# A change to a kernel

A Trainium2 kernel in raw Bass. Each change is traced through the code before it is run; then its result is given, and at the end why.

## The inputs

From the reference program:

~~~python
kernel_name = 'mk_hybrid_d1_jaxref_r8_d144c7'
~~~

The reference program's inputs, by name, type and shape:

~~~text
L0_attn_a_x: float32 [4, 1024, 128]
L0_attn_a_ln1_w: float32 [128]
L0_attn_a_ln1_b: float32 [128]
L0_attn_a_ln2_w: float32 [128]
L0_attn_a_ln2_b: float32 [128]
L0_attn_a_time_decay: float32 [128]
L0_attn_a_time_first: float32 [128]
L0_attn_a_tmk: float32 [128]
L0_attn_a_tmv: float32 [128]
L0_attn_a_tmr: float32 [128]
L0_attn_a_att_kw: float32 [128, 128]
L0_attn_a_att_vw: float32 [128, 128]
L0_attn_a_att_rw: float32 [128, 128]
L0_attn_a_att_ow: float32 [128, 128]
L0_attn_a_f_tmk: float32 [128]
L0_attn_a_f_tmr: float32 [128]
L0_attn_a_f_kw: float32 [512, 128]
L0_attn_a_f_rw: float32 [128, 128]
L0_attn_a_f_vw: float32 [128, 512]
L0_attn_b_Wq: float32 [128, 128]
L0_attn_b_bq: float32 [128]
L0_attn_b_Wk: float32 [128, 128]
L0_attn_b_bk: float32 [128]
L0_attn_b_Wv: float32 [128, 128]
L0_attn_b_bv: float32 [128]
L0_attn_b_Wo: float32 [128, 128]
L0_attn_b_bo: float32 [128]
L0_attn_b_gamma: float32 [128]
L0_attn_b_beta: float32 [128]
L0_attn_b_rel_bias: float32 [16, 32, 32]
L0_ffn_gate: float32 [128, 8]
L0_ffn_W1: float32 [8, 128, 256]
L0_ffn_b1: float32 [8, 256]
L0_ffn_W2: float32 [8, 256, 128]
L0_ffn_b2: float32 [8, 128]
~~~

## The kernel

This version passes the check below. Parts that the changes do not touch are left out, as marked.

~~~python
from contextlib import ExitStack
import numpy as np
import concourse.bass as bass
from concourse import mybir
F32 = mybir.dt.float32
BF16 = mybir.dt.bfloat16
F32R = mybir.dt.float32r
ALU = mybir.AluOpType
ACT = mybir.ActivationFunctionType
AX = mybir.AxisListType
P = 128
B, T, C = 4, 1024, 128
N = B * T
CH = 512
NCH = N // CH
NBLK = N // P
FB = 4
E, HB = 8, 2
# ... lines 19 to 21 left out
SW = 17
# ... lines 23 to 47 left out
class Steps:
    def __init__(self, sem, names):
        self.sem, self.names = sem, names
    def start(self, eng):
        eng.sem_inc(self.sem, len(self.names))
    def at(self, name, it):
        return it * len(self.names) + (self.names.index(name) + 1)
    def wait(self, eng, name, it):
        eng.wait_ge(self.sem, self.at(name, it))
def build(nc, x, w, out):
    with ExitStack() as ctx:
        def sb(name, shape, dt=F32):
            return ctx.enter_context(nc.sbuf_tensor(name, shape, dt))
        def sem(name):
            return ctx.enter_context(nc.semaphore(name))
        bank = [ctx.enter_context(nc.psum_tensor(f"bank{i}", [P, CH], F32)) for i in range(3)]
        psum_pair = [ctx.enter_context(nc.psum_tensor(f"pair{i}", [P, 2, CH], F32)) for i in range(2)]
        bank += [psum_pair[0][:, 0, :], psum_pair[0][:, 1, :], psum_pair[1][:, 0, :], psum_pair[1][:, 1, :]]
        bank.append(ctx.enter_context(nc.psum_tensor("bank7", [P, CH], F32)))
        bank = [b if i in (3, 4, 5, 6) else b[:, :] for i, b in enumerate(bank)]
        X = sb("X", [P, N])
        H = sb("H", [P, B * (T + 1) + CH + 1])
        centre = sb("centre", [P, P])
        mean_at = sb("mean_at", [P, 31 + NCH])
        parts_at = sb("parts_at", [P, 2])
        ident = sb("ident", [P, P])
        ident16 = sb("ident16", [P, P], BF16)
        pick = sb("pick", [P, NBLK], BF16)
        pick_e = sb("pick_e", [P, E], BF16)
        tie = sb("tie", [P, E])
        mask = sb("mask", [P, CH])
        mask_t = sb("mask_t", [P, P], BF16)
        vecs = sb("vecs", [P, 15])
# ... lines 81 to 89 stand in the diff
        ln_scratch = sb("ln_scratch", [P, 4, CH])
        with ExitStack() as room:
            HG_HI, HG_LO = (room.enter_context(nc.sbuf_tensor(name, [P, 4, HB, CH], F32R))
                            for name in ("gated_hi", "gated_lo"))
        XC = sb("XC", [P, N])
        XP = sb("XP", [P, N])
        with ExitStack() as room:
            w1_hi, w1_lo = (room.enter_context(nc.sbuf_tensor(name, [P, E, HB * P], F32R))
                            for name in ("w1_hi", "w1_lo"))
            w2_hi, w2_lo = (room.enter_context(nc.sbuf_tensor(name, [P, E, HB, P], F32R))
# ... lines 100 to 102 left out
        OPERANDS = 4 * E * HB * P + 2 * (N + CH)
        ARENA = 30 * 1024
        arena = sb("arena", [P, ARENA])
        used = [0]
        def cut(*dims, dt=F32):
            n = int(np.prod(dims))
# ... lines 109 to 111 left out
            assert used[0] <= ARENA, used
# ... lines 113 to 120 left out
        progs = {k: [] for k in ("pe", "dve", "act", "pool", "sp")}
        def vec(i):
            return vecs[:, i:i + 1]
        def col(t, a, n=CH):
            return t[:, bass.ds(a, n)]
        s_x = [sem(f"x_batch{i}_loaded") for i in range(B)]
# ... lines 127 to 133 stand in the diff
        n_const = 16 * len(consts)
        waits_met = {e.engine: sem(f"waits_met_{n}") for n, e in (("dve", nc.vector), ("pool", nc.gpsimd))}
        def apart(e):
            e.sem_inc(waits_met[e.engine], 1)
        def load_sp(sp):
            for c in range(4):
                sp.dma_start(X[:, c * T:(c + 1) * T], x[:, c * T:(c + 1) * T]).then_inc(s_x[c], 16)
            for dst, src in consts:
                sp.dma_start(dst, src).then_inc(s_const, 16)
        def load_act(act):
            for dst, src in first_consts:
                act.dma_start(dst, src).then_inc(s_first, 16)
# ... lines 146 to 157 stand in the diff
        def layer_norm(tag, src, keep_first, double, affine, shifted, pe_first, dve_first, wait_src=None):
            cent = sem(f"{tag}_centred")
            copied = sem(f"{tag}_copied")
            squared = sem(f"{tag}_squared")
# ... lines 162 to 175 stand in the diff
                pe_first(e)
                for c in range(NCH + 1):
                    if c < NCH:
                        if c >= 2:
                            e.wait_ge(copied, c - 1)
                        if wait_src:
                            wait_src(e, c)
                        e.matmul(bank[c % 2], centre[:, :], src[:, c * CH:(c + 1) * CH],
                                 start=True, stop=True).then_inc(cent, 1)
                    if c >= 1:
                        e.wait_ge(squared, c)
                        for g in range(4):
                            m = e.matmul(PV[32 * g:32 * g + 32], mean_at[:, NCH - c:NCH - c + 32],
                                         SQ[(c - 1) % 2][:, g * P:(g + 1) * P], start=(c == 1), stop=(c == NCH),
                                         skip_group_check=True)
# ... lines 191 to 197 stand in the diff
                        for i in range(4):
                            m = e.matmul(bank[3 + 2 * (c % 2) + s][:, i * P:(i + 1) * P],
                                         pick[:, 4 * c + i:4 * c + i + 1].to_broadcast([P, P]),
                                         rp[:, s, :], start=True, stop=True)
                    m.then_inc(spread, 1)
            def dve(e):
                dve_first(e)
                for c in range(NCH):
# ... lines 206 to 208 left out
                def step(ins):
                    n[0] += 1
                    ins.then_inc(dchain, 1)
                    e.wait_ge(dchain, n[0])
                e.wait_ge(summed, NCH)
# ... lines 214 to 216 left out
                step(e.tensor_scalar(ve, PV, EPS, None, ALU.add))
                e.wait_ge(rooted, 1)
                step(e.reciprocal(r1, sd))
                if double:
                    step(e.tensor_tensor(t1, PV, r1, ALU.mult))
                    step(e.tensor_tensor(t1, t1, r1, ALU.mult))
                    step(e.tensor_scalar(t1, t1, EPS, None, ALU.add))
                    e.wait_ge(rooted, 2)
                    step(e.reciprocal(r2, sd))
                    step(e.tensor_tensor(r12, r1, r2, ALU.mult))
                parts = [r12] if double else [r1]
                if keep_first:
                    parts.append(r1)
                for s, r in enumerate(parts):
                    a, q = rp[:, s, :], lr[:, s, :]
                    step(e.tensor_copy(a, r))
                    step(e.scalar_tensor_tensor(out=q, in0=a, scalar=parts_at[:, 0:1], in1=r,
                                                op0=ALU.mult, op1=ALU.add))
# ... lines 235 to 243 stand in the diff
                    hc = H[:, hcol(c):hcol(c) + CH]
                    if affine:
                        if c >= 2:
                            e.wait_ge(done, c - 1)
                        hc = TMP[c % 2]
                    ins = e.tensor_tensor(hc, xc, bank[3 + 2 * (c % 2)], ALU.mult)
                    ins.then_inc(normed, 1)
                    if keep_first:
                        e.tensor_tensor(XP[:, c * CH:(c + 1) * CH], xc, bank[4 + 2 * (c % 2)],
                                        ALU.mult).then_inc(normed, 1)
            def act(e):
                for c in range(NCH):
# ... lines 256 to 259 left out
                e.wait_ge(dchain, 1)
                e.activation(var[1][:, :], var[0][:, :], ACT.Sqrt).then_inc(rooted, 1)
                if double:
                    e.wait_ge(dchain, 5)
                    e.activation(var[1][:, :], var[3][:, :], ACT.Sqrt).then_inc(rooted, 1)
                if affine:
                    for c in range(NCH):
                        e.wait_ge(normed, scales * c + 1)
                        e.activation(H[:, hcol(c):hcol(c) + CH], TMP[c % 2], ACT.Identity,
                                     scale=vec(affine[0]), bias=vec(affine[1])).then_inc(done, 1)
# ... lines 270 to 272 left out
            if affine:
                return lambda e, c: e.wait_ge(done, c)
            return lambda e, c: e.wait_ge(normed, scales * c)
        def time_mix():
# ... lines 277 to 285 left out
            G1, G3, PM = [[cut(CH), cut(CH)] for _ in range(3)]
            NUM, DN, RW = G1, G3, PM
# ... lines 288 to 301 left out
            def f_pool(e):
                pool.start(e)
                with e.Fori(1, B + 1) as it:
                    for c in range(2):
                        dve.wait(e, f"m{c}", it)
                        act.wait(e, f"ex{c}", it - 1)
                        e.tensor_tensor(EA[c][:, 2, :], PP[:, c * CH:(c + 1) * CH], PM[c],
                                        ALU.subtract).then_inc(pool.sem, 1)
                    for c in range(2):
                        act.wait(e, f"ex{c}", it)
                        dve.wait(e, f"bb{c}", it)
                        e.tensor_tensor(G3[c], EX[c][:, 2, :], BB[:, c * CH:(c + 1) * CH],
                                        ALU.mult).then_inc(pool.sem, 1)
                        pool.wait(e, f"h{c}", it)
                        e.tensor_tensor(G3[c], G3[c], EX[c][:, 3, :], ALU.add).then_inc(pool.sem, 1)
                        e.tensor_tensor(G1[c], EX[c][:, 2, :], AA[:, c * CH:(c + 1) * CH],
                                        ALU.mult).then_inc(pool.sem, 1)
            def f_act(e):
# ... lines 320 to 322 left out
                with e.Fori(1, B + 1) as it:
# ... lines 324 to 335 left out
            def f_pe(e):
                e.wait_ge(ready, 3)
                def kvr_of(c, first):
                    for m in range(3):
                        for half in range(2):
                            last = e.matmul(bank[3 * c + m], wm[:, m, half, :], col(H, first - half),
                                            start=(half == 0), stop=(half == 1))
                    last.then_inc(kvr, 1)
                kvr_of(0, 1)
                kvr_of(1, 1 + CH)
                def body(it, last):
                    if not last:
# ... lines 348 to 357 left out
                with e.Fori(1, B) as it:
                    body(it, False)
                body(B, True)
            def f_dve(e):
# ... lines 362 to 366 left out
                e.tensor_scalar(mix1, vecs[:, TMK:TMR + 1], -1.0, 1.0, ALU.mult, ALU.add).then_inc(ready, 1)
                e.wait_ge(ready, 2)
                for m in range(3):
                    e.tensor_scalar(wm[:, m, 0, :], wts[:, m, :], vecs[:, TMK + m:TMK + m + 1], None, ALU.mult)
                    last = e.tensor_scalar(wm[:, m, 1, :], wts[:, m, :], mix1[:, m:m + 1], None, ALU.mult)
                last.then_inc(ready, 1)
                e.tensor_scalar(negw, negw, -1.0, None, ALU.mult).then_inc(ready, 1)
# ... lines 374 to 378 left out
                def add(c, it):
                    e.wait_ge(owd, it * 2 + (c - 1))
                    xp = col(XP, it * T - T + c * CH)
                    e.tensor_tensor(xp, bank[6 + c], xp, ALU.add).then_inc(tm_added, 1)
                def body(it, first):
# ... lines 384 to 407 left out
                    for c in range(2):
                        act.wait(e, f"ex{c}", it)
# ... lines 410 to 429 left out
                    def rw(c):
                        w_(f"ns{c}")
                        inc(e.tensor_tensor(RW[c], NUM[c], DN[c], ALU.mult))
# ... lines 433 to 441 left out
                with e.Fori(2, B + 1) as it:
                    body(it, False)
                add(0, B)
                add(1, B)
            for k, f in (("sp", f_sp), ("pool", f_pool), ("act", f_act), ("pe", f_pe), ("dve", f_dve)):
# ... lines 447 to 450 left out
        def channel_mix(wait_h):
            wk, wr, wv = cut(FB * P), cut(P), cut(FB, P)
            mix1 = cut(2)
            TK, TR, XK, XR = [[cut(CH), cut(CH)] for _ in range(4)]
            R = [cut(FB, CH), cut(FB, CH)]
            Q = [cut(FB, CH), cut(FB, CH)]
# ... lines 457 to 461 left out
            hidden = sem("cm_hidden_done")
# ... lines 463 to 471 left out
            def f_pe(e):
                e.sem_inc(hidden, 6)
                e.wait_ge(load, 48)
                with e.Fori(1, B + 1) as it:
                    for c in range(2):
                        mixed.wait(e, f"xr{c}", it)
                        for m in range(FB):
                            if m % 2 == 0:
                                act.wait(e, ("ra", "rb")[m // 2] + str(1 - c), it - 1 if c == 0 else it)
                            last = e.matmul(psum_pair[m // 2][:, m % 2, :], wk[:, m * P:(m + 1) * P], XK[c],
                                            start=True, stop=True)
                            if m % 2:
                                last.then_inc(hidden, 1)
                        act.wait(e, f"sg{c}", it - 1)
                        e.matmul(bank[c], wr, XR[c], start=True, stop=True).then_inc(hidden, 1)
                    for c in range(2):
# ... lines 488 to 490 left out
                        for m in range(FB):
                            last = e.matmul(bank[(2, 7)[c]], wv[:, m, :], Q[c][:, m, :],
                                            start=(m == 0), stop=(m == FB - 1))
                        last.then_inc(out_d, 1)
            def f_act(e):
                act.start(e)
                with e.Fori(1, B + 1) as it:
                    for c in range(2):
                        for k in range(2):
                            e.wait_ge(hidden, it * 6 + (3 * c + k + 1))
# ... lines 501 to 504 left out
                        e.wait_ge(hidden, it * 6 + (3 * c + 3))
                        dve.wait(e, f"kv{c}", it - 1)
                        e.activation(SR[c], bank[c], ACT.Sigmoid).then_inc(act.sem, 1)
            def f_pool(e):
                tm_done(e)
                pool.start(e)
                with e.Fori(1, B + 1) as it:
                    for c in range(2):
                        at = it * T + (c * CH - T)
                        dve.wait(e, f"xa{c}", it - 1)
                        e.tensor_tensor(XS[c], col(X, at), col(XP, at), ALU.add).then_inc(pool.sem, 1)
                    for c in range(2):
                        act.wait(e, f"rb{c}", it)
                        e.tensor_tensor(Q[c][:, 2:4, :], R[c][:, 2:4, :], R[c][:, 2:4, :],
                                        ALU.mult).then_inc(pool.sem, 1)
            def f_dve(e):
                wait_h(e, NCH)
                e.tensor_scalar(mix1, vecs[:, FTMK:FTMR + 1], -1.0, 1.0, ALU.mult, ALU.add).then_inc(ready, 1)
# ... lines 523 to 525 left out
                def mixes(it):
                    for c in range(2):
                        at = it * (T + 1) + (c * CH - T)
                        e.wait_ge(hidden, it * 6 - 3 + 3 * c)
                        for t, m in ((TK, 0), (TR, 1)):
                            e.tensor_scalar(t[c], col(H, at - 1), mix1[:, m:m + 1], None, ALU.mult)\
                                .then_inc(mixed.sem, 1)
                        mixed.wait(e, f"tk{c}", it)
                        e.scalar_tensor_tensor(out=XK[c], in0=col(H, at), scalar=vec(FTMK), in1=TK[c],
                                               op0=ALU.mult, op1=ALU.add).then_inc(mixed.sem, 1)
                        mixed.wait(e, f"tr{c}", it)
                        e.scalar_tensor_tensor(out=XR[c], in0=col(H, at), scalar=vec(FTMR), in1=TR[c],
                                               op0=ALU.mult, op1=ALU.add).then_inc(mixed.sem, 1)
                def body(it, last):
                    for c in range(2):
                        act.wait(e, f"ra{c}", it)
                        e.tensor_tensor(Q[c][:, 0:2, :], R[c][:, 0:2, :], R[c][:, 0:2, :], ALU.mult)\
                            .then_inc(dve.sem, 1)
                    if not last:
                        mixes(it + 1)
                    for c in range(2):
                        at = it * T + (c * CH - T)
                        e.wait_ge(out_d, it * 2 + (c - 1))
                        act.wait(e, f"sg{c}", it)
                        e.tensor_tensor(KV[c], bank[(2, 7)[c]], SR[c], ALU.mult).then_inc(dve.sem, 1)
                        dve.wait(e, f"kv{c}", it)
                        pool.wait(e, f"xs{c}", it)
                        e.tensor_tensor(col(X, at), KV[c], XS[c], ALU.add).then_inc(dve.sem, 1)
                mixes(1)
                with e.Fori(1, B) as it:
                    body(it, False)
                body(B, True)
            for k, f in (("sp", f_sp), ("pool", f_pool), ("act", f_act), ("pe", f_pe), ("dve", f_dve)):
                progs[k].append(f)
            return dve
        def experts(tag, before, wait_h, last_stage):
            used[0] = OPERANDS
            w1, w2 = cut(E, HB * P), cut(E, HB, P)
            gw = cut(32)
# ... lines 565 to 570 stand in the diff
            G3 = arena[:, r0:r0 + NBLK * P // 2].bitcast(BF16).rearrange("p (b n) -> p b n", b=NBLK)
            LP, PA, KA, O1, O2 = (cut(NBLK, E) for _ in range(5))
            m1, m2, m3 = cut(NBLK), cut(NBLK), cut(NBLK)
            load = sem(f"{tag}_weights")
            zero = sem(f"{tag}_zeroed")
            logit = sem(f"{tag}_logits")
            lt_in = sem(f"{tag}_logits_in_sbuf")
            lg_turned = sem(f"{tag}_logits_turned")
            lg_in = sem(f"{tag}_logits_token_major")
            chain = sem(f"{tag}_gate_chain")
            expd = sem(f"{tag}_gate_exp")
# ... lines 582 to 587 stand in the diff
            added = sem(f"{tag}_added")
            AHEAD, Y_AHEAD = 2, 4
            LEAD = 3
            hi_done = sem(f"{tag}_hidden_hi")
            lo_done = sem(f"{tag}_hidden_lo")
# ... lines 593 to 596 left out
            def f_sp(e):
                before(e)
                for dst, src in ((gw[:, 0:E], w["gate"]), (w1, w["W1"]), (w2, w["W2"])):
                    e.dma_start(dst, src).then_inc(load, 16)
                if last_stage:
                    stored = sem("stored")
                    with e.Fori(1, NCH + 1) as it:
                        e.wait_ge(added, it + AHEAD)
                        e.dma_start(out[:, bass.ds(it * CH - CH, CH)], col(X, it * CH - CH)).then_inc(stored, 16)
                    e.wait_ge(stored, 16 * NCH)
            def f_pool(e):
                before(e)
                e.memset(gw[:, E:32], 0.0)
                e.memset(GT[:, N:N + CH], 0.0)
                e.memset(G3, 0.0).then_inc(zero, 1)
# ... lines 612 to 614 left out
                e.tensor_tensor(w1_lo[:], w1, w1_hi[:].bitcast(F32), ALU.subtract).then_inc(w_split, 1)
                for c in range(NCH):
                    r = slice(c * CH, (c + 1) * CH)
                    e.wait_ge(hi_in, c + 1)
                    e.tensor_tensor(h_lo[:, r], H[:, r], h_hi[:, r].bitcast(F32), ALU.subtract).then_inc(in_split, 1)
                e.wait_ge(w_hi, 2)
                e.tensor_tensor(w2_lo[:], w2, w2_hi[:].bitcast(F32), ALU.subtract).then_inc(w_split, 1)
# ... lines 622 to 624 left out
            def f_pe(e):
                def hidden(s, at, ex):
                    for k in range(HB):
                        ks = slice(k * P, (k + 1) * P)
                        e.matmul(psum_pair[s][:, k, :], w1_hi[:, ex, ks], col(h_hi, at), start=True, stop=False)
# ... lines 630 to 638 stand in the diff
                    for g in range(4):
                        c = 4 * half + g
                        wait_h(e, c + 1)
                        m = e.matmul(lt_bank[half][32 * g:32 * g + 32], gw, H[:, c * CH:(c + 1) * CH],
                                     start=True, stop=True)
                    m.then_inc(logit, 1)
                for half in range(2):
                    e.wait_ge(lt_in, half + 1)
                    for k in range(4):
                        m = e.transpose(lg_bank[half][:, k * P:(k + 1) * P], LT[half][:, k * P:(k + 1) * P], ident[:, :])
# ... lines 649 to 656 stand in the diff
                        e.wait_ge(turned_s, q - 1)
# ... lines 658 to 690 stand in the diff
                                hi, lo = HG_HI[:, ex % 4, k, :], HG_LO[:, ex % 4, k, :]
                                e.matmul(yb, w2_hi[:, ex, k, :], hi, start=False, stop=False)
                                e.matmul(yb, w2_hi[:, ex, k, :], lo, start=False, stop=False)
                                m = e.matmul(yb, w2_lo[:, ex, k, :], hi, start=False,
                                             stop=(ex == E - 1 and k == HB - 1))
                            m.then_inc(y_done, 1)
            def f_act(e):
# ... lines 698 to 700 left out
                def hi_of_input(half):
                    for c in range(4 * half, 4 * half + 4):
                        wait_h(e, c + 1)
                        r = slice(c * CH, (c + 1) * CH)
# ... lines 705 to 708 left out
                def token_major(half):
                    e.wait_ge(lg_turned, half + 1)
                    src = lg_bank[half].rearrange("p (k g r) -> p g k r", k=4, g=4)[:, :, :, 0:E]
# ... lines 712 to 714 left out
                logits_in(0)
                hi_of_input(1)
                logits_in(1)
                token_major(0)
                token_major(1)
# ... lines 720 to 726 stand in the diff
                    for k in range(HB):
                        ins = e.activation(R[ex % 2][:, k, :], psum_pair[ex % 2][:, k, :], ACT.Relu,
                                           bias=b1[:, ex * HB + k:ex * HB + k + 1])
                    ins.then_inc(relu_d, 1)
                relu(0, 0)
                with e.Fori(1, NCH // 2 + 1) as it:
                    for cc in range(2):
                        for ex in range(E):
                            s = it * 2 * E + ((cc - 2) * E + ex)
                            relu(s + 1, (ex + 1) % E)
# ... lines 737 to 743 stand in the diff
                    n[0] += 1
                    ins.then_inc(chain, 1)
                    if dep:
                        e.wait_ge(chain, n[0])
                e.wait_ge(load, n_load)
                if tag == "f1":
                    e.wait_ge(s_b2, 96)
                    b2c = sem("b2_chain")
                    cnt = [0]
                    def st(ins):
# ... lines 754 to 764 stand in the diff
                e.wait_ge(lg_in, 2)
                step(e.tensor_reduce(m1, lg, AX.X, ALU.max))
                step(e.tensor_tensor(LP, lg, over(m1), ALU.subtract))
                e.wait_ge(expd, 1)
                step(e.tensor_reduce(m1, PA, AX.X, ALU.max))
                step(e.tensor_tensor(KA, PA, over(m1), ALU.is_ge))
                step(e.tensor_tensor(KA, KA, tie_b, ALU.mult))
                step(e.tensor_reduce(m2, KA, AX.X, ALU.max))
                step(e.tensor_tensor(O1, KA, over(m2), ALU.is_equal))
                step(e.scalar_tensor_tensor(out=LP, in0=O1, scalar=-2.0, in1=PA, op0=ALU.mult, op1=ALU.add))
                step(e.tensor_reduce(m1, LP, AX.X, ALU.max))
                step(e.tensor_tensor(KA, LP, over(m1), ALU.is_ge))
                step(e.tensor_tensor(KA, KA, tie_b, ALU.mult))
                step(e.tensor_reduce(m2, KA, AX.X, ALU.max))
                step(e.tensor_tensor(O2, KA, over(m2), ALU.is_equal))
                step(e.tensor_tensor(O1, O1, O2, ALU.add))
                step(e.tensor_tensor(PA, PA, O1, ALU.mult))
                step(e.tensor_reduce(m3, PA, AX.X, ALU.add))
                step(e.reciprocal(m1, m3))
                step(e.tensor_tensor(PA, PA, over(m1), ALU.mult))
                e.wait_ge(zero, 1)
                step(e.tensor_copy(G3[:, :, 0:E], PA))
                step(e.tensor_tensor(KA, PA, G3[:, :, 0:E], ALU.subtract))
# ... lines 788 to 793 stand in the diff
                    e.tensor_copy(GT[:, q * CH:(q + 1) * CH], turn[q % 2][:, 0:CH]).then_inc(turned_s, 1)
# ... lines 795 to 802 stand in the diff
                                    bank[1 + ex % 2].unsqueeze(1).to_broadcast([P, HB, CH]),
                                    ALU.mult).then_inc(gated, 1)
                def add(chunk, cc):
                    e.wait_ge(y_done, (chunk + 1) * E + Y_AHEAD)
                    xc = col(X, chunk * CH)
                    e.tensor_tensor(xc, bank[(0, 7)[cc]], xc, ALU.add).then_inc(added, 1)
                def body(it, first):
# ... lines 810 to 823 stand in the diff
                add(NCH - 1, 1)
# ... lines 825 to 830 stand in the diff
            return lambda e: e.wait_ge(added, NCH + AHEAD)
        scr_q = nc.dram_tensor("scratch_q_parts", (B, 3, 2, P, CH), BF16, kind="Internal").ap()
        scr_k = nc.dram_tensor("scratch_k_parts", (B, 3, P, T), BF16, kind="Internal").ap()
        scr_v = nc.dram_tensor("scratch_values", (B, HG, P, VG), F32, kind="Internal").ap()
        scr_rel = nc.dram_tensor("scratch_bias_parts", (HG, 3, HG, S, T), BF16, kind="Internal").ap()
        scr_max = nc.dram_tensor("scratch_max_parts", (HG, 3, HG * 8, P), BF16, kind="Internal").ap()
        def attention(before, wait_h):
# ... lines 838 to 851 left out
            QF, KF, QR, KR = (XC[:, i * T:(i + 1) * T] for i in range(4))
            half_ = 3 * T // 2
            Q3, K3 = ([m.bitcast(BF16).rearrange("p (a n) -> p a n", a=3) for m in (XP[:, at:at + half_], cut(half_))]
                      for at in (0, half_))
# ... lines 856 to 892 left out
            def step(hg, with_max, before_=None):
                ev, left = [], list(ITEMS) if with_max else []
                for i in range(NP_):
                    for half in range(2):
                        t = 2 * i + half
                        ev.append(("scores", t, hg, 0))
                        if before_:
                            ev += ending(t, *before_)
                        for _ in range(SPREAD[t]):
                            if left:
                                ev.append(("piece", left.pop(0), hg, 0))
                    if i >= 1:
                        ev.append(("pv", i - 1, hg, 0))
                    if i == HALF_END[0] + 2:
                        ev.append(("turn_out", 0, hg, 0))
                return ev + [("piece", p, hg, 0) for p in left]
# ... lines 909 to 922 left out
            def batch(last):
                first = step(0, True, (HG - 1, -1))
                cut_at = first.index(("scores", HEAD_T, 0, 0))
                rest = first[cut_at:]
                for hg in range(1, HG):
                    rest += step(hg, not last or hg < 2, (hg - 1, 0))
                    if last and hg == HG - 1:
# ... lines 930 to 944 left out
            assert n_body == IPB
# ... lines 946 to 952 left out
            def over_batches(eng, head, body):
                head()
                with eng.Fori(1, B) as it:
                    body(it, False)
                body(B, True)
            def load_slot(e, b, hg):
                bs = bass.ds(b, 1)
                rows = slice(hg * 32, (hg + 1) * 32)
                def move(dst, src):
                    e.dma_start(dst, src).then_inc(slot_ld[hg], 16)
                for part, row, reps in ((0, 0, 3), (1, 3 * D, 2), (2, 5 * D, 1)):
# ... lines 964 to 977 left out
            def send_maxima(e, n, slot, par):
# ... lines 979 to 981 left out
                rows = scr_max[slot].rearrange("t r i -> t (r i)")
                e.dma_start(QL[MAX0:ROWS, slot].rearrange("p a j n -> p (a j n)"), rows).then_inc(nm_loaded[slot], 16)
# ... lines 984 to 989 left out
            def f_sp(e):
# ... lines 991 to 1001 left out
                def load_grid(hg):
                    e.wait_ge(rel_st[hg % 2], 16 * (hg // 2) + 16)
                    for p in range(3):
                        rows = slice(REL0 + p * SW, REL0 + (p + 1) * SW)
# ... lines 1006 to 1019 left out
                for st, n in ((stored[0], 32), (stored[1], 32), (v_stored, 16)):
                    e.sem_inc(st, n)
# ... lines 1022 to 1028 left out
                for st, n in ((stored[0], 64), (stored[1], 64), (v_stored, 48)):
                    e.wait_ge(st, n)
# ... lines 1031 to 1047 left out
            def f_pool(e):
# ... lines 1049 to 1051 left out
                def split_maxima(n, par, after):
# ... lines 1053 to 1056 left out
                    e.tensor_scalar(N3[par][0:32, 0, :], NF[0:32], 1.0, None, ALU.mult).then_inc(nm_chain, 1)
                    e.wait_ge(nm_chain, n * 3 + 1)
                    e.tensor_tensor(NR[0:32], NF[0:32], N3[par][0:32, 0, :], ALU.subtract).then_inc(nm_chain, 1)
                    e.wait_ge(nm_chain, n * 3 + 2)
                    apart(e)
                    e.tensor_scalar(N3[par][0:32, 1, :], NR[0:32], 1.0, None, ALU.mult).then_inc(nm_chain, 1)
# ... lines 1063 to 1072 left out
            def f_act(e):
# ... lines 1074 to 1110 left out
                e.sem_inc(exp_done, 2)
                e.sem_inc(os_done, 1)
                def turned(it, hg, half, last=False):
# ... lines 1114 to 1116 left out
                def copy_out(it, hg, half, last=False):
                    e.wait_ge(pv_done, it * 40 + (10 * hg + HALF_END[half] + 1 + NPB - 40))
                    e.wait_ge(ring_ready, turned(it, hg - 1, half, last and hg > 1) if hg else turned(it, HG - 1, half) - IPB)
# ... lines 1120 to 1144 left out
            def f_pe(e):
# ... lines 1146 to 1155 left out
                wait_h(e, NCH)
# ... lines 1157 to 1198 left out
                e.sem_inc(pv_done, NPB)
# ... lines 1200 to 1263 left out
            def f_dve(e):
                for hg in range(HG):
                    full, rest_, parts = ((QF, QR, Q3), (KF, KR, K3))[hg % 2]
                    parts = parts[0]
# ... lines 1268 to 1270 left out
                    e.tensor_copy(parts[:, 0, :], full).then_inc(rel_ch, 1)
                    e.wait_ge(rel_ch, 4 * hg + 1)
                    e.tensor_tensor(rest_, full, parts[:, 0, :], ALU.subtract).then_inc(rel_ch, 1)
                    e.wait_ge(rel_ch, 4 * hg + 2)
                    e.tensor_copy(parts[:, 1, :], rest_).then_inc(rel_ch, 1)
                    e.wait_ge(rel_ch, 4 * hg + 3)
                    e.tensor_tensor(parts[:, 2, :], rest_, parts[:, 1, :], ALU.subtract).then_inc(rel_ch, 1)
                dve_s.start(e)
                for st in rel_st:
                    e.wait_ge(st, 16 * HG // 2)
                with e.Fori(1, B // 2 + 1) as it2:
                    for bb in range(2):
# ... lines 1283 to 1289 left out
                        e.tensor_tensor(QR, QF, Q3[bb][:, 0, :], ALU.subtract).then_inc(dve_s.sem, 1)
                        dve_s.wait(e, "k1", it)
                        e.tensor_tensor(KR, KF, K3[bb][:, 0, :], ALU.subtract).then_inc(dve_s.sem, 1)
# ... lines 1293 to 1297 left out
                        e.tensor_tensor(Q3[bb][:, 2, :], QR, Q3[bb][:, 1, :], ALU.subtract).then_inc(dve_s.sem, 1)
                        dve_s.wait(e, "k2", it)
                        e.tensor_tensor(K3[bb][:, 2, :], KR, K3[bb][:, 1, :], ALU.subtract).then_inc(dve_s.sem, 1)
                def item(pieces, par, bk, no):
                    for i, (j, qb, _, n, diag, c0) in enumerate(pieces):
                        src = bk[:, c0:c0 + n]
                        if diag:
                            apart(e)
                            ins = e.tensor_tensor_reduce(dump[no % 2][i][:, 0:n], src, mask[:, CH - n:CH], 1.0,
                                                         1e8 * NEG, ALU.add, ALU.max,
# ... lines 1308 to 1314 left out
                def maxima(n, bk):
                    if not isinstance(n, int) or n >= 1:
                        e.wait_ge(nm_ready, n)
                    e.tensor_scalar(NF[0:32], bk[0:32, 0:P], -1.0, None, ALU.mult).then_inc(ring_free, 1)
                no = 0
                for g in range(2):
                    for i, p in enumerate(ITEMS):
# ... lines 1322 to 1330 left out
                def run(events, it0):
                    for kind, arg, hg, db, local in events:
# ... lines 1333 to 1344 left out
                        elif kind == "turn_out":
# ... lines 1346 to 1349 left out
                            e.tensor_tensor(o.rearrange("p k (j d) -> p k j d", j=HG), v[:, :, :, 0:D],
                                            RC[arg].unsqueeze(3).to_broadcast([P, 4, HG, D]), ALU.mult)\
# ... lines 1352 to 1354 left out
                        elif kind == "out":
                            xc = col(X, it * T + (arg * CH - T))
                            e.scalar_tensor_tensor(out=xc, in0=bk, scalar=vec(BO), in1=xc, op0=ALU.add,
                                                   op1=ALU.add).then_inc(ring_free, 1)
                over_batches(e, lambda: run(HEAD, 1), lambda it, last: run(LAST if last else BODY, it))
            for k, f in (("sp", f_sp), ("pool", f_pool), ("act", f_act), ("pe", f_pe), ("dve", f_dve)):
# ... lines 1361 to 1371 left out
        def wait_ln1(e):
            h1(e, NCH)
# ... lines 1374 to 1396 left out
        def _(e):
            for f in progs["sp"]:
# ... lines 1399 to 1415 left out
def bf16_bits(a):
    return (np.ascontiguousarray(a, dtype=np.float32).view(np.uint32) >> 16).astype(np.uint16)
def shape_constants():
    eye = np.eye(P, dtype=np.float32)
    mean_at = np.zeros((P, 31 + NCH), np.float32)
    mean_at[:, [NCH - 1, 2 * NCH - 1, 3 * NCH - 1]] = 1.0 / C
    pick = np.zeros((P, NBLK), np.float32)
    parts_at = np.zeros((P, 2), np.float32)
    pick_e = np.zeros((P, E), np.float32)
    for p in range(3):
        for g in range(4):
# ... lines 1427 to 1433 stand in the diff
    m = np.zeros((T, S), np.float32)
    for n in range(T - 1):
        m[n, n // k] += k - n % k
        m[n, min(n // k + 1, S - 1)] += n % k
    keys = np.zeros((3 * SW + 3, T), np.float32)
    for p in range(3):
        keys[p * SW:(p + 1) * SW, :T // 2] = m[:T // 2, :SW].T
# ... lines 1441 to 1447 stand in the diff
        "grid_t": np.ascontiguousarray(m.T), "key_rows": bf16_bits(keys),
    }
def layouts(inp):
    a = {k: np.asarray(v) for k, v in inp.items()}
# ... lines 1452 to 1454 left out
    t = {
        "x": a[A + "x"].reshape(N, C).T,
        "vecs": np.stack([a[A + k] for k in ("ln1_w", "ln1_b", "ln2_w", "ln2_b", "time_decay", "time_first",
                                             "tmk", "tmv", "tmr", "f_tmk", "f_tmr")]
                         + [a[Bt + k] for k in ("gamma", "beta", "bo", "bv")], axis=1),
        "bqk": np.stack([by_width(a[Bt + "bq"]), by_width(a[Bt + "bk"])], axis=1),
        "att_kvr": np.stack([a[A + "att_kw"].T, a[A + "att_vw"].T, a[A + "att_rw"].T], axis=1),
# ... lines 1462 to 1464 left out
        "f_vw": a[A + "f_vw"].T.reshape(FB, P, C).transpose(1, 0, 2),
        "gate": a[F + "gate"],
        "W1": a[F + "W1"].transpose(1, 0, 2),
        "b1": a[F + "b1"].reshape(E * HB, P).T,
        "W2": a[F + "W2"].reshape(E, HB, P, C).transpose(2, 0, 1, 3),
        "b2": a[F + "b2"],
        "wqkv": np.stack([by_width(a[Bt + "Wq"]).T, by_width(a[Bt + "Wk"]).T, a[Bt + "Wv"].T], axis=1),
# ... lines 1472 to 1474 left out
    return {k: np.ascontiguousarray(v) for k, v in t.items()}
def kernel(**inputs):
# ... lines 1477 to 1480 left out
    for name, v in {**layouts(inputs), **shape_constants()}.items():
        arrays[f"in_{name}"] = v
        aps[name] = nc.dram_tensor(f"in_{name}", v.shape, mybir.dt.from_np(v.dtype), kind="ExternalInput").ap()
        if v.dtype == np.uint16:
            aps[name] = aps[name].bitcast(BF16)
    out = nc.dram_tensor("out", (C, N), F32, kind="ExternalOutput").ap()
# ... lines 1487 to 1489 left out
    return np.ascontiguousarray(r.results[0]["out"].T).reshape(B, T, C)
~~~

## The check

Each version is built for the chip and then run in the instruction-level simulator with its race detector on. The run must end, and the outputs must be finite and agree with the reference within bounds. A version can fail by a data race, a semaphore race, a deadlock, NaN or inf, wrong values, a read of memory that it has not written, or a refusal by the build. The simulator fills memory that was never written with NaN and refuses most reads of bytes that still belong to an earlier tile. The race detector takes semaphore waits and drains, with what follows from them, as order. Queue order serves between TensorE's matmuls and transposes, except in the row-tile case below; on another engine it does not order a compute instruction's write after an earlier compute instruction's read, whatever the distance. It also counts as data races, when nothing orders them, two engines on one PSUM bank and 32-partition quadrant, reads included; two matmuls from different row tiles of one tiling mode into one bank and quadrant; and two Pool instructions in which different Q7 cores both read or both write the same 16 partitions, the cores being counted from each operand's start partition. A wait on an engine's compute instruction covers its earlier compute instructions. Most reads of SBUF or PSUM bytes last written under another tensor's name are refused, padding included.

## Change 1, to the kernel above

~~~diff
--- before.py
+++ after.py
@@ -81,9 +81,10 @@
         (LN1W, LN1B, LN2W, LN2B, DECAY, FIRST, TMK, TMV, TMR, FTMK, FTMR, GAM, BET, BO, BV) = range(15)
         bqk = sb("bqk", [P, 2])
         b1 = sb("b1", [P, E * HB])
-        b2rep = sb("b2rep", [P, 3, P])
-        b2p = sb("b2p", [P, 3, P], BF16)
-        b2t = sb("b2t", [P, 2, P])
+        b2_at = sb("b2_at", [P, 2])
+        b2rep = sb("b2rep", [P, P])
+        b2p = sb("b2p", [P, P], BF16)
+        b2t = sb("b2t", [P, P])
         var = [sb(f"lnv{i}", [P, P]) for i in range(6)]
         rp = sb("rp", [P, 2, P], BF16)
         lr = sb("lr", [P, 2, P])
@@ -127,7 +128,7 @@
         s_first = sem("first_constants_loaded")
         s_const = sem("constants_loaded")
         first_consts = [(centre[:, :], w["centre"]), (mean_at[:, :], w["mean_at"])]
-        consts = [(parts_at[:, :], w["parts_at"]), (ident[:, :], w["ident"]),
+        consts = [(parts_at[:, :], w["parts_at"]), (b2_at[:, :], w["b2_at"]), (ident[:, :], w["ident"]),
                   (ident16[:, :], w["ident16"]), (pick[:, :], w["pick"]), (pick_e[:, :], w["pick_e"]),
                   (tie[:, :], w["tie"]), (mask[:, :], w["mask"]), (mask_t[:, :], w["mask_t"]), (vecs[:, :], w["vecs"]),
                   (bqk[:, :], w["bqk"]), (b1[:, :], w["b1"])]
@@ -146,12 +147,11 @@
         s_b2 = sem("b2_loaded")
         s_b2z = sem("b2_zeroed")
         def zero_b2(pool):
-            pool.memset(b2rep[:, :, :], 0.0).then_inc(s_b2z, 1)
+            pool.memset(b2rep[:, :], 0.0).then_inc(s_b2z, 1)
         def load_b2(sp):
             sp.wait_ge(s_b2z, 1)
-            for k in range(3):
-                for part in range(3 - k):
-                    sp.dma_start(b2rep[part * E:(part + 1) * E, k, :], w["b2"]).then_inc(s_b2, 16)
+            for k in range(6):
+                sp.dma_start(b2rep[k * E:(k + 1) * E, :], w["b2"]).then_inc(s_b2, 16)
         progs["pool"].append(zero_b2)
         progs["sp"] += [load_sp, load_b2]
         progs["act"].append(load_act)
@@ -162,14 +162,14 @@
             summed = sem(f"{tag}_summed")
             dchain = sem(f"{tag}_dve_chain")
             rooted = sem(f"{tag}_rooted")
-            scaled = sem(f"{tag}_scale_parts")
             spread = sem(f"{tag}_spread")
             normed = sem(f"{tag}_normed")
-            done = sem(f"{tag}_done")
+            done = sem(f"{tag}_done") if affine else None
             SQ = [ln_scratch[:, i, :] for i in (0, 1)]
             TMP = [ln_scratch[:, i, :] for i in (2, 3)]
             PV = bank[2][:, 0:P]
             scales = 2 if keep_first else 1
+            CHAIN = 2 + (5 if double else 0) + 5 * scales
             def hcol(c):
                 return c * CH + (c // 2 + 1 if shifted else 0)
             def pe(e):
@@ -191,7 +191,7 @@
                         m.then_inc(summed, 1)
                 for c in range(NCH):
                     if c == 0:
-                        e.wait_ge(scaled, 1)
+                        e.wait_ge(dchain, CHAIN)
                     if c >= 2:
                         e.wait_ge(normed, scales * (c - 1))
                     for s in range(scales):
@@ -235,9 +235,8 @@
                     step(e.tensor_copy(a, q))
                     step(e.scalar_tensor_tensor(out=q, in0=a, scalar=parts_at[:, 1:2], in1=q,
                                                 op0=ALU.mult, op1=ALU.add))
-                    last = e.tensor_copy(a, q)
-                    if s == len(parts) - 1:
-                        last.then_inc(scaled, 1)
+                    step(e.tensor_copy(a, q))
+                assert n[0] == CHAIN
                 for c in range(NCH):
                     e.wait_ge(spread, c + 1)
                     xc = XC[:, c * CH:(c + 1) * CH]
@@ -565,6 +564,7 @@
             LT = [cut(CH), cut(CH)]
             lg = cut(NBLK, E)
             GT = cut(N + CH, dt=BF16)
+            GC = [ln_scratch[:, i, 0:CH // 2].bitcast(BF16) for i in range(2)]
             HGT = [cut(HB, CH), cut(HB, CH)]
             r0 = used[0]
             R = [cut(HB, CH), cut(HB, CH)]
@@ -582,6 +582,8 @@
             turned = sem(f"{tag}_gates_turned")
             turned_s = sem(f"{tag}_gates_in_sbuf")
             z_done = sem(f"{tag}_hidden_done")
+            gates_in = sem(f"{tag}_gates_spread")
+            chunk_in = sem(f"{tag}_chunk_gates")
             relu_d = sem(f"{tag}_relu_done")
             gated = sem(f"{tag}_gated")
             y_done = sem(f"{tag}_expert_out_done")
@@ -630,9 +632,12 @@
                         e.matmul(psum_pair[s][:, k, :], w1_hi[:, ex, ks], col(h_lo, at), start=False, stop=False)
                         m = e.matmul(psum_pair[s][:, k, :], w1_lo[:, ex, ks], col(h_hi, at), start=False, stop=True)
                     return m
-                def spread_gate(s, at, ex):
-                    return e.matmul(bank[1 + s], pick_e[:, ex:ex + 1].to_broadcast([P, P]), col(GT, at),
-                                    start=True, stop=True)
+                def spread_gates(gc, ex):
+                    for r in range(2):
+                        rows = slice(32 * r, 32 * r + 32)
+                        m = e.matmul(bank[1 + r], pick_e[rows, ex + r:ex + r + 1].to_broadcast([32, P]),
+                                     gc[rows], start=True, stop=True)
+                    m.then_inc(gates_in, 1)
                 e.wait_ge(load, n_load)
                 e.wait_ge(zero, 1)
                 for half in range(2):
@@ -649,8 +654,8 @@
                     m.then_inc(lg_turned, 1)
                 e.wait_ge(w_split, 1)
                 e.wait_ge(in_split, 1)
-                hidden(0, 0, 0)
-                hidden(1, 0, 1)
+                hidden(0, 0, 0).then_inc(z_done, 1)
+                hidden(1, 0, 1).then_inc(z_done, 1)
                 e.wait_ge(chain, N_GATE)
                 for q in range(NCH):
                     if q >= 2:
@@ -658,33 +663,32 @@
                     for i in range(4):
                         m = e.transpose(turn[q % 2][:, i * P:(i + 1) * P], G3[:, 4 * q + i, :], ident16[:, :])
                     m.then_inc(turned, 1)
-                def z(s, at, ex):
-                    spread_gate(s, at, ex)
-                    hidden(s, at, ex).then_inc(z_done, 1)
-                e.wait_ge(turned_s, NCH)
+                def z(place, at, ex, gc):
+                    e.wait_ge(relu_d, place - 1 + AHEAD)
+                    hidden(ex % 2, at, ex).then_inc(z_done, 1)
+                    if ex % 2 == 0:
+                        e.wait_ge(gated, place + AHEAD)
+                        spread_gates(gc, ex)
+                e.wait_ge(chunk_in, 1)
+                spread_gates(GC[0], 0)
                 e.wait_ge(w_split, 2)
                 e.wait_ge(zero, 2)
-                for ex in range(2):
-                    spread_gate(ex, 0, ex).then_inc(z_done, 1)
-                e.wait_ge(relu_d, 1 + AHEAD)
-                e.wait_ge(gated, 1 + AHEAD)
-                z(0, 0, 2)
+                z(2, 0, 2, GC[0])
                 with e.Fori(1, NCH // 2 + 1) as it:
                     for cc in range(2):
                         yb = bank[(0, 7)[cc]]
                         at = it * 2 * CH + (cc - 2) * CH
                         for ex in range(E):
                             s = it * 2 * E + ((cc - 2) * E + ex)
-                            e.wait_ge(relu_d, s + (LEAD - 1) + AHEAD)
-                            e.wait_ge(gated, s + (LEAD - 1) + AHEAD)
                             if ex + LEAD < E:
-                                z((ex + LEAD) % 2, at, ex + LEAD)
+                                z(s + LEAD, at, ex + LEAD, GC[cc])
                             else:
-                                z((ex + LEAD) % 2, at + CH, ex + LEAD - E)
+                                if ex + LEAD == E:
+                                    e.wait_ge(chunk_in, it * 2 + cc)
+                                z(s + LEAD, at + CH, ex + LEAD - E, GC[1 - cc])
                             if ex == 0:
                                 e.wait_ge(added, it * 2 + (cc - 2) + AHEAD - 1)
-                                for k in range(3):
-                                    e.matmul(yb, b2p[:, k, :], col(GT, at), start=(k == 0), stop=False)
+                                e.matmul(yb, b2p[0:64, :], GC[cc][0:64], start=True, stop=False)
                             e.wait_ge(hi_done, s + 1 + AHEAD)
                             e.wait_ge(lo_done, s + 1 + AHEAD)
                             for k in range(HB):
@@ -720,7 +724,7 @@
                 e.wait_ge(chain, 2)
                 e.activation(PA, LP, ACT.Exp).then_inc(expd, 1)
                 e.sem_inc(relu_d, AHEAD)
-                e.wait_ge(chain, N_GATE)
+                e.wait_ge(turned, NCH)
                 def relu(s, ex):
                     e.wait_ge(z_done, s + 1)
                     e.wait_ge(gated, s - 1 + AHEAD)
@@ -737,7 +741,7 @@
                             e.wait_ge(gated, s + 1 + AHEAD)
                             e.wait_ge(y_done, s - 3 + Y_AHEAD)
                             e.activation(HG_HI[:, ex % 4], HGT[ex % 2], ACT.Copy).then_inc(hi_done, 1)
-            N_GATE = 2 + 16 + 5
+            N_GATE = 2 + 16 + 7
             def f_dve(e):
                 n = [0]
                 def step(ins, dep=True):
@@ -754,11 +758,11 @@
                         cnt[0] += 1
                         ins.then_inc(b2c, 1)
                         e.wait_ge(b2c, cnt[0])
-                    st(e.tensor_copy(b2p[:, :, :], b2rep[:, :, :]))
-                    st(e.tensor_tensor(b2t[:, :, :], b2rep[:, 1:3, :], b2p[:, 1:3, :], ALU.subtract))
-                    st(e.tensor_copy(b2p[:, 1:3, :], b2t[:, :, :]))
-                    st(e.tensor_tensor(b2t[:, 1, :], b2t[:, 1, :], b2p[:, 2, :], ALU.subtract))
-                    st(e.tensor_copy(b2p[:, 2, :], b2t[:, 1, :]))
+                    st(e.tensor_copy(b2p[:, :], b2rep[:, :]))
+                    for k, full in enumerate((b2rep, b2t)):
+                        st(e.scalar_tensor_tensor(out=b2t[:, :], in0=b2p[:, :], scalar=b2_at[:, k:k + 1],
+                                                  in1=full[:, :], op0=ALU.mult, op1=ALU.add))
+                        st(e.tensor_copy(b2p[:, :], b2t[:, :]))
                 def over(t):
                     return t.unsqueeze(2).to_broadcast([P, NBLK, E])
                 tie_b = tie[:, :].unsqueeze(1).to_broadcast([P, NBLK, E])
@@ -788,6 +792,8 @@
                 step(e.tensor_copy(G3[:, :, E:2 * E], KA))
                 step(e.tensor_tensor(LP, KA, G3[:, :, E:2 * E], ALU.subtract))
                 step(e.tensor_copy(G3[:, :, 2 * E:3 * E], LP))
+                step(e.tensor_copy(G3[:, :, 32:32 + 3 * E], G3[:, :, 0:3 * E]), False)
+                step(e.tensor_copy(G3[:, :, 3 * E:4 * E], G3[:, :, 0:E]))
                 assert n[0] == N_GATE
                 for q in range(NCH):
                     e.wait_ge(turned, q + 1)
@@ -795,8 +801,9 @@
                 e.sem_inc(gated, AHEAD)
                 e.sem_inc(added, AHEAD)
                 e.sem_inc(lo_done, AHEAD)
-                def gate(s, ex):
+                def gate(s, pair, ex):
                     e.wait_ge(relu_d, s + 1 + AHEAD)
+                    e.wait_ge(gates_in, pair + 1)
                     e.wait_ge(hi_done, s - 1 + AHEAD)
                     e.wait_ge(lo_done, s - 1 + AHEAD)
                     e.tensor_tensor(HGT[ex % 2], R[ex % 2],
@@ -810,14 +817,14 @@
                     for cc in range(2):
                         for ex in range(E):
                             s = it * 2 * E + ((cc - 2) * E + ex)
-                            gate(s + 1, (ex + 1) % E)
+                            gate(s + 1, it * E + ((cc - 2) * E + ex + 1) // 2, (ex + 1) % E)
                             e.wait_ge(gated, s + 1 + AHEAD)
                             e.wait_ge(hi_done, s + 1 + AHEAD)
                             e.tensor_tensor(HG_LO[:, ex % 4], HGT[ex % 2], HG_HI[:, ex % 4].bitcast(F32),
                                             ALU.subtract).then_inc(lo_done, 1)
                             if ex == LEAD and not (first and cc == 0):
                                 add(it * 2 + (cc - 3), 1 - cc)
-                gate(0, 0)
+                gate(0, 0, 0)
                 body(1, True)
                 with e.Fori(2, NCH // 2 + 1) as it:
                     body(it, False)
@@ -825,6 +832,18 @@
             def f_pool2(e):
                 e.sem_inc(y_done, Y_AHEAD)
                 e.sem_inc(hi_done, AHEAD)
+                e.wait_ge(turned_s, NCH)
+                for c in range(2):
+                    e.tensor_copy(GC[c][0:64], GT[0:64, c * CH:(c + 1) * CH]).then_inc(chunk_in, 1)
+                def copy_chunk(n, buf):
+                    e.wait_ge(gates_in, n * (E // 2) - E // 2)
+                    e.wait_ge(y_done, n * E - 2 * E + 1 + Y_AHEAD)
+                    apart(e)
+                    e.tensor_copy(buf[0:64], col(GT, n * CH)[0:64]).then_inc(chunk_in, 1)
+                with e.Fori(1, NCH // 2) as it:
+                    for c in range(2):
+                        copy_chunk(it * 2 + c, GC[c])
+                copy_chunk(NCH, GC[0])
             for k, f in (("sp", f_sp), ("pool", f_pool), ("pool", f_pool2), ("act", f_act), ("pe", f_pe),
                          ("dve", f_dve)):
                 progs[k].append(f)
@@ -1427,7 +1446,10 @@
             rows = slice(32 * g + NCH * p, 32 * g + NCH * (p + 1))
             pick[rows, g::4] = np.eye(NCH)
             parts_at[rows] = [(0, 0), (-1, 0), (-1, -1)][p]
-        pick_e[p * E:(p + 1) * E] = np.eye(E)
+        pick_e[p * E:(p + 1) * E] = pick_e[32 + p * E:32 + (p + 1) * E] = np.eye(E)
+    b2_at = np.zeros((P, 2), np.float32)
+    b2_at[24:32] = (-1, -1)
+    b2_at[32:48] = (-1, 0)
     mask = np.zeros((P, CH), np.float32)
     mask[:, CH - P:] = np.where(np.arange(P)[None, :] > np.arange(P)[:, None], NEG, 0.0)
     k = (T - 1) // (S - 1)
@@ -1441,7 +1463,7 @@
         keys[p * SW:(p + 1) * SW, T // 2:] = m[T // 2:, S - SW:].T
     keys[3 * SW:] = 1.0
     return {
-        "centre": eye - np.float32(1.0 / C), "mean_at": mean_at, "parts_at": parts_at, "ident": eye, "ident16": bf16_bits(eye),
+        "centre": eye - np.float32(1.0 / C), "mean_at": mean_at, "parts_at": parts_at, "b2_at": b2_at, "ident": eye, "ident16": bf16_bits(eye),
         "pick": bf16_bits(pick), "pick_e": bf16_bits(pick_e),
         "tie": np.tile((E - np.arange(E)).astype(np.float32), (P, 1)), "mask": mask,
         "mask_t": bf16_bits(mask[:, CH - P:].T),
~~~

### Trace

1. The hunks in order:
 - Constants: `b2_at` is new; `b2rep`, `b2p`, `b2t` shrink to [P, P].
 - `consts` gains `b2_at`.
 - `zero_b2`/`load_b2`: six DMAs to rows 0..47 on `s_b2`.
 - `layer_norm`: `scaled` is removed, `done` exists only if affine, and PE waits `dchain` at `CHAIN`; the last copy becomes a `step`.
 - `experts`: `GC`, two bf16 chunk buffers in `ln_scratch`; semaphores `gates_in`, `chunk_in`.
 - PE: `spread_gates` fills banks 1 and 2 per pair of experts; `z` has its own waits; one 64-row b2 matmul.
 - ACT: waits `turned` instead of `chain`.
 - DVE: `N_GATE` 25, b2 split rewritten, two more G3 copies, `gate` waits `gates_in`.
 - Pool: copies GT chunks into `GC`.
 - Host: `pick_e` rows 32..55, `b2_at`.

2. Does `CHAIN` match the steps? The ve add and reciprocal give 2; the double branch gives t1, t1, t1, r2, r12 = 5; each part gives copy, stt, copy, stt, copy = 5. The total is 2 + 5 + 5 * scales, and `parts` has `scales` entries. The increment is on the last copy into `rp`, so the PE wait covers `rp`. Closed. `done` is used in the printed lines only under `if affine`.

3. Is the b2 product still right? GT rows are 0-7 hi, 8-15 mid, 16-23 lo, 24-31 hi, 32-39 hi, 40-47 mid, 48-55 lo, 56-63 zero. For `b2_at` (0,0) rows 0-23, both passes keep b2 and `b2p` = hi. For (-1,-1) rows 24-31, b2t = b2 - hi, b2p = mid, then b2t - mid, b2p = lo. For (-1,0) rows 32-47, b2p = mid. The rows multiply to hi·hi, mid·hi, lo·hi, hi·lo, hi·mid, mid·mid, the same six products as before. Rows 48-63 of `b2rep` are zeroed by `zero_b2`. The six DMAs reach 96, as `e.wait_ge(s_b2, 96)` needs. Closed.

4. Do the G3 additions order correctly? The copy to 32:56 reads 0:24 after a waited step; the next writes 24:32, which the first does not read. Two steps raise `N_GATE` from 23 to 25. Closed.

5. R shares the arena region of G3 (2048 floats each, from `r0`). `z_done` now rises before the transposes read G3, so could relu(0) overwrite it? ACT first does `e.wait_ge(turned, NCH)`, which covers all 32 transposes. Closed.

6. Are the new operands legal? `pick_e[32:64]` and `gc[32:64]` start at partition 32, a permitted row tile. r = 0 writes bank 1 and r = 1 writes bank 2, so the two row tiles never share a bank. The 64-row b2 matmul and the full-array W2 matmuls into `yb` are of different tiling modes. The Pool copy goes SBUF to SBUF on partitions 0-63 at both ends.

7. Is `GC` protected? For chunk n, Pool waits `gates_in` 4n - 4, all spreads of chunks 0..n-2, and `y_done` 8n - 15 + 4, the first y of chunk n-2, behind its b2 matmul. For n = 2 these are 4 and 5; for n = 8 they are 28 and 53. `chunk_in` counts 2 + 6 + 1 = 9; PE waits `it * 2 + cc`: 2 at the first chunk, 9 at the last. The counts agree, and GT[N:N+CH] is zeroed for chunk 8.

8. Does `z` deadlock in its first trips? `spread_gates(GC[0], 0)` gives `gates_in` 1. `z(2, 0, 2, ...)` waits `relu_d` 3 (relu 0) and, after its hidden matmuls, `gated` 4, so gates 0 and 1. relu(1) needs `z_done` 2, already given by the early hidden(1). gate(1) needs pair 0, present, and `hi_done` 2, the initial AHEAD. Both can run. Closed.

9. Middle trip, PE at s with s + 3 even: it waits `gated` ≥ s + 5, that is gate(s + 2). DVE issues that gate in its own trip s + 1, after lo(s), which needs hi(s), which needs y(s - 4). None needs y(s), before which PE stands. relu(s + 2) needs hidden(s + 2), issued in PE trip s - 1. So a middle trip progresses, provided DVE has a trip s + 1.

10. Last trip: what is s, and does DVE have a trip s + 1? With it = 4, cc = 1, ex = 7, s = 4 * 16 + (-8 + 7) = 63. Here ex + LEAD = 10, so PE calls `z(s + LEAD, at + CH, ex + LEAD - E, GC[1 - cc])` with place = 66 and ex = 2. Its first wait is `relu_d` ≥ 65 + 2 = 67; relu runs for 0..64, 65 increments plus 2, exactly 67. That passes. Since ex = 2 is even, `e.wait_ge(gated, place + AHEAD)` asks for 68.

11. How high can `gated` go? DVE gives `e.sem_inc(gated, AHEAD)` = 2, then `gate(0, 0, 0)`, then `gate(s + 1, ...)` for s = 0..63. That is 65 gates, final value 67. After the loop DVE has only `add(NCH - 1, 1)`. The replaced wait was `s + (LEAD - 1) + AHEAD` = 67 at s = 63, exactly the total. The new wait for an even ex is one higher and has no matching gate(65).

12. Could the previous such wait hide an earlier stop? At s = 61, place = 64, ex = 0: it asks for 66, gates 0..63, and DVE's trip 62 issues gate(63). It passes. At s = 62, ex is 1, so there is no `gated` wait. So the first unmeetable wait is at s = 63.

13. Consequence: PE stands before the y matmuls of s = 63, so `y_done` stays below 8 * 8 + 4 = 68. DVE's `add(7, 1)` waits for 68, `added` never reaches NCH + AHEAD, and everything after this stage stops. No other printed line increments `gated`; the left-out ones in `experts` would have to supply the missing count, while the old final demand matched the printed total exactly.

14. Weighing: the splits, chunk buffer and bank use close under the waits traced. The lookahead for the pair at place 66 waits for a gate that the DVE program never issues. This does not depend on schedule and occurs in the first `experts` call. The forecast is a hang of TensorE on `gated` ≥ 68 with the semaphore at 67.

Verdict before the run: it deadlocks (chance of passing: 3 in 100).

### Result

The version deadlocked.

~~~text
DeadlockException: Deadlock detected!
simulate(): machine quiescent with 23 timeline(s) still parked — deadlock:
  core 0 I-2283: parked on SemWait { wait: SyncWait { sync_type: semaphore, id: 169, ant_name: Some("f1_added"), wait_mode: sem_ge_imm, wait_value: Some(10), wait_reg: None }, receive_overhead_ns: 35 }
  core 0 I-3438: parked on SemWait { wait: SyncWait { sync_type: semaphore, id: 167, ant_name: Some("f1_gated"), wait_mode: sem_ge_reg, wait_value: None, wait_reg: Some("PE_tmp_3435") }, receive_overhead_ns: 29 }
  core 0 I-7806: parked on SemWait { wait: SyncWait { sync_type: semaphore, id: 168, ant_name: Some("f1_expert_out_done"), wait_mode: sem_ge_imm, wait_value: Some(68), wait_reg: None }, receive_overhead_ns: 7 }
[cut]
~~~

## Trying a fix

Steps 10 and 11 found it: I-3438 is TensorE's `f1_gated` wait, for 68 against 67; I-2283 (`f1_added`, 10) and I-7806 (`f1_expert_out_done`, 68) follow, as step 13 says; the cut hides the rest. Spreading each pair at its odd place needs no missing gate.

~~~diff
--- before.py
+++ after.py
@@ -667,7 +667,7 @@
                     e.wait_ge(relu_d, place - 1 + AHEAD)
                     hidden(ex % 2, at, ex).then_inc(z_done, 1)
-                    if ex % 2 == 0:
-                        e.wait_ge(gated, place + AHEAD)
-                        spread_gates(gc, ex)
+                    if ex % 2:
+                        e.wait_ge(gated, place - 1 + AHEAD)
+                        spread_gates(gc, ex - 1)
                 e.wait_ge(chunk_in, 1)
                 spread_gates(GC[0], 0)
~~~

The last spread moves to place 65 at s = 62 and asks for `gated` 66, within 67. It still follows both gates of the previous pair. `gates_in` ends at 33, exactly what gate(64) needs; each pair arrives one DVE trip before its first gate. Pool's counts stay reachable: a chunk's last spread falls at ex = 4, ahead of the next `chunk_in` wait. The risk left is a fault that the hang hid, in banks or row tiles. Chance of passing: 84 in 100.

The patched version passed the check.

The run confirms that the wait closes and that the check finds no second fault behind it; the patched version was not run on a chip. The patch cures the fault: it drops the padding spread for place 66 and still waits for both gates of the previous pair before banks 1 and 2 are overwritten. It gives up one TensorE trip of lead, since each pair after the first is spread at its odd place.

## Why change 1 failed

The deciding rule is arithmetic in the code: a wait for at least a count needs a supply that reaches it, initial credit included, in the last trip as well as in the middle ones. Before the change the demand `s + (LEAD - 1) + AHEAD` ended exactly at the total, with nothing to spare. A chip would hang too (not run): the debugging page of the Trainium skill lists unsatisfiable semaphore waits as a cause of hangs.

The trace in hindsight. The forecast was right. Steps 10 and 11 decided it by setting the final demand against the supply, and step 12 correctly clears the trips before it. Step 13 gives the chain that the message shows. The patched version passes with only the place of the spread moved, which settles in the simulator the doubts closed in steps 2 to 7 on the b2 split, the G3 copies, row tiles and `GC` reuse; the `gated` demand of step 9's middle trip now stands one TensorE trip later, at the same count. Step 13 noted that left-out lines might increment `gated`; the result shows that they do not make up the count.

To carry over. When a change moves or strengthens a wait in a software-pipelined loop, compute its value in the last trip, padding lookahead included, and compare it with the total of all increments of that semaphore, initial credit included.
